# A change to a kernel

A Trainium2 kernel in raw Bass. Each change is traced through the code before it is run; then its result is given, and at the end why.

## The inputs

From the reference program:

~~~python
kernel_name = 'mk_vit_tower_cls_d1_tok_img768_r4_f1ec3d'
~~~

The reference program's inputs, by name, type and shape:

~~~text
x: float32 [64, 3, 96, 96]
cls_tok: float32 [1, 1, 192]
L0_tok_W: float32 [192, 768]
L0_tok_b: float32 [192]
L0_attn_qkv_w: float32 [576, 192]
L0_attn_qkv_b: float32 [576]
L0_attn_ln_g: float32 [192]
L0_attn_ln_b: float32 [192]
L0_ffn_f_know: float32 [128, 192, 128]
L0_ffn_r_know: float32 [128, 128, 192]
L0_ffn_W_fk: float32 [192, 64]
L0_ffn_b_fk: float32 [64]
L0_ffn_W_rk: float32 [192, 64]
L0_ffn_b_rk: float32 [64]
L0_ffn_emb_fk: float32 [128, 64]
L0_ffn_emb_rk: float32 [128, 64]
~~~

## The kernel

This version passes the check below. Parts that the changes do not touch are left out, as marked.

~~~python
import numpy as np
import concourse.bass as bass
from concourse import mybir
from contextlib import ExitStack
# ... lines 5 to 10 stand in the diff
AX = mybir.AxisListType
BATCH, CH, IMG, PATCH = 64, 3, 96, 16
HP = IMG // PATCH
TOK = HP * HP + 1
D = 192
DH = D // 2
# ... lines 17 to 23 left out
G_IMG = 8
GROUPS = BATCH // G_IMG
TILES = G_IMG // 2
SPAN = 64 + TOK
PAD = TOK + 2
SUB = G_IMG // 2 * CH * HP
LINE = PATCH * IMG
VG = 3
VGROUPS = HEADS // VG
VW = HD + 1
EXPERTS, RANK, DS, TOPK = 128, 128, 64, 4
TOKENS = BATCH * TOK
ROWS = 128
TTILES = -(-TOKENS // ROWS)
PTOK = TTILES * ROWS
# ... lines 39 to 45 stand in the diff
BODY = SB * RING
FIRST = 32
HELD = EXPERTS * FIRST
PER_TILE = ROWS // FIRST
FIXED = HELD // (BODY * ROWS)
MAX_BLOCKS = (SPREAD * ROWS * TOPK + EXPERTS * (ROWS - 1 - FIRST)) // ROWS
STEPS = -(-MAX_BLOCKS // BODY)
BLOCKS = STEPS * BODY
ALL_STEPS = FIXED + STEPS
# ... lines 55 to 63 stand in the diff
def ring_order():
    uses = [("pixels", 0, u) for u in range(4)]
    uses += [("project", 0, n) for n in range(2)] + [("pixels", 1, u) for u in range(4)]
    for g in range(GROUPS + 1):
        if g + 1 < GROUPS:
            uses += [("project", g + 1, n) for n in range(2)]
        uses += [("turned", t, 0) for t in tiles_of(g)]
        if g + 2 < GROUPS:
            uses += [("pixels", g + 2, u) for u in range(4)]
        uses += [("logits", t, 0) for t in tiles_of(g)]
# ... lines 74 to 80 stand in the diff
    ctx = ExitStack()
    with ctx:
        phase = [ctx]
        def sb(name, shape, dt=F32):
            return phase[0].enter_context(nc.sbuf_tensor(name, shape, dt))
        def sem(name):
            return ctx.enter_context(nc.semaphore(name))
        bank = [ctx.enter_context(nc.psum_tensor(f"bank{i}", [128, 512], F32)) for i in range(8)]
        h2_dram = nc.dram_tensor("h2_dram", [PTOK, D], F32, kind="Internal").ap()
        wide_dram = [nc.dram_tensor(f"wide_dram{b}", [SLOTS, D], F32, kind="Internal").ap() for b in range(2)]
        mid_dram = [nc.dram_tensor(f"mid_dram{b}", [SLOTS, RANK], F32, kind="Internal").ap() for b in range(2)]
        ident = sb("ident", [128, 128])
        ones = sb("ones", [128, 128])
        before = sb("before", [128, 128], BF16)
        after = sb("after", [128, 128], BF16)
        upto = sb("upto", [128, 128], BF16)
        ones_bf = sb("ones_bf", [128, 1], BF16)
        iota_n = sb("iota_n", [128, EXPERTS])
        iota_blk = sb("iota_blk", [128, BLOCKS])
        r_mat = sb("r_mat", [DH + 1, 2, 2 * EXPERTS])
        h2r = sb("h2r", [ROWS, TTILES, D])
        mv2 = sb("mv2", [ROWS, TTILES, 2])
# ... lines 103 to 110 left out
        owner = sb("owner", [1, 2, 2, BLOCKS], I32)
# ... lines 112 to 116 left out
        steps_used = sb("steps_used", [1, 2, 2], I32)
# ... lines 118 to 125 left out
        phase[0] = ExitStack()
# ... lines 127 to 138 left out
        emb_nrm = sb("emb_nrm", [128, 2, DS])
        embT = sb("embT", [DS, 2, EXPERTS])
        wr_nat = sb("wr_nat", [DH, 2, 2, DS])
        wrT = sb("wrT", [DS, 2, D])
        br_col = sb("br_col", [DS, 2])
# ... lines 144 to 174 stand in the diff
        rr = sb("rr", [128, TILES + 3])
        rt = sb("rt", [128, TILES + 3])
        top8 = [sb(f"top8_{i}", [ROWS, 2, 8]) for i in range(3)]
        idx8 = [sb(f"idx8_{i}", [ROWS, 2, 8], U32) for i in range(3)]
        nmax = [sb(f"nmax{i}", [ROWS, 2]) for i in range(3)]
# ... lines 180 to 184 left out
        phase[0] = ExitStack()
        diag = sb("diag", [128, 2, 128])
        phase[0].close()
        phase[0] = ctx
        pick = sb("pick", [ROWS, 2 * TOPK, EXPERTS])
# ... lines 190 to 194 left out
        base_b = sb("base_b", [128, 2 * EXPERTS])
# ... lines 196 to 199 left out
        phase[0] = ExitStack()
# ... lines 201 to 233 left out
        phase[0] = ExitStack()
        matrices = sb("matrices", [128, EXPERTS * 256])
        phase[0].close()
        phase[0] = ctx
# ... lines 238 to 245 left out
        consts = sem("consts")
# ... lines 247 to 250 left out
        dve_step = sem("dve_step")
# ... lines 252 to 283 left out
        scores_read = sem("scores_read")
# ... lines 285 to 288 left out
        o_read = sem("o_read")
# ... lines 290 to 301 left out
        exp_done = sem("exp_done")
        hot_ready = sem("hot_ready")
        rank_filled = sem("rank_filled")
        rank_copied = sem("rank_copied")
        hot_used = sem("hot_used")
# ... lines 307 to 314 stand in the diff
        t_filled = [sem(f"t_filled{p}") for p in range(4)]
        t_copied = [sem(f"t_copied{p}") for p in range(4)]
        y_filled = [sem(f"y_filled{p}") for p in range(4)]
        y_copied = [sem(f"y_copied{p}") for p in range(4)]
        y_stored = [[sem(f"y_stored{p}_{r}") for r in range(RING)] for p in range(4)]
        experts_done = [sem(f"experts_done{p}") for p in range(4)]
        gathered = [[sem(f"gathered{p}_{i}") for i in range(2)] for p in range(2)]
        mid_ready = sem("mid_ready")
        mid_out = [sem(f"mid_out{i}") for i in range(2)]
# ... lines 324 to 327 left out
        block = ctx.enter_context(nc.Block())
        lines_view = x.rearrange("b c (hp r) w -> (b c hp) (r w)", r=PATCH)
        f_view = f_know.rearrange("n (p j) r -> p n (j r)", j=2)
        r_view = r_know.rearrange("n r d -> r n d")
        @block.sync
        def _(sp):
            sp.sem_inc(stored, 1)
            for p in range(4):
                for r in range(RING):
                    if p == 0:
                        sp.sem_inc(y_stored[p][r], 1)
# ... lines 339 to 341 left out
            for lo, hi in ((0, 96), (96, SPAN)):
                sp.dma_start(tok_bias[lo:hi], tok_b.partition_broadcast(hi - lo)).then_inc(bias_loaded, 16)
# ... lines 344 to 347 left out
            for dst, src in (
# ... lines 349 to 357 left out
                sp.dma_start(dst, src, allow_slow_non_contiguous=True).then_inc(w_loaded, 16)
            sp.wait_ge(consts, 1)
# ... lines 360 to 368 left out
            def store_group(g):
                sp.wait_ge(h2_ready, TILES * (g + 1))
                for a in range(2):
                    rows = h2_dram[bass.ds(g * G_IMG * TOK, G_IMG * TOK), :]
                    view = rows.rearrange("(t a n) d -> n t a d", a=2, n=TOK)
                    for lo, hi in ((0, 32), (32, TOK)):
                        sp.dma_start(view[lo:hi, :, a, :], h2[64 * a + lo:64 * a + hi]).then_inc(stored, 16)
            def load_lines(g1):
                for s in range(2):
                    sp.wait_ge(patches_ready, 2 * (g1 - 1) + s + 1)
                    row = g1 * (2 * SUB) + s * SUB
                    sp.dma_start(lines[s][:], lines_view[bass.ds(row, SUB), :]).then_inc(lines_loaded[s], 16)
# ... lines 381 to 383 left out
            def reload(g):
# ... lines 385 to 387 left out
                lo, hi = READY[g], READY[g + 1]
                sp.dma_start(h2r[:, lo:hi, :], h2_tiles[:, lo:hi, :]).then_inc(h2r_loaded, 16)
            sp.wait_ge(tail_zeroed, 16)
            zero_slots(-1)
# ... lines 392 to 398 stand in the diff
                zero_slots(g)
                if g == GROUPS - 2:
                    sp.wait_ge(h_ready, 2 * GROUPS)
                    sp.wait_ge(ring_emptied, 2 + RING_USE["pixels", GROUPS - 1, 3] + 1)
# ... lines 403 to 405 left out
                    sp.wait_ge(scores_done, TILES * (GROUPS - 1))
                    load_f(range(2, 3))
                if g == GROUPS - 1:
                    sp.wait_ge(cat_ready, 2 * GROUPS)
                    sp.wait_ge(queries_filled, GROUPS)
                    sp.wait_ge(v_filled, 4 * GROUPS)
# ... lines 412 to 414 left out
            sp.wait_ge(res_used, GROUPS + 1)
            sp.wait_ge(stored, 64 * GROUPS + 1)
            load_f(range(4, EXPERTS // CHUNK))
            def load_rows(ph, s, r):
                layer, b = PHASES[ph]
                src, width = ((wide_dram[b], D), (mid_dram[b], RANK))[layer]
                rows = src[bass.ds((s * RING + r) * (SB * ROWS), SB * ROWS), :]
                sp.dma_start(xs[r][:, :, 0:width], rows.rearrange("(k p) d -> p k d", p=ROWS))\
                  .then_inc(xs_loaded[ph][r], 16)
            def load_r(n, landed):
                dst = matrices[:, n * CHUNK * D:(n + 1) * CHUNK * D].rearrange("p (n k) -> p n k", k=D)
                sp.dma_start(dst, r_view[:, n * CHUNK:(n + 1) * CHUNK, :]).then_inc(landed, 16)
            def expert_rows(ph, ahead):
                layer, b = PHASES[ph]
                out_width = (RANK, D)[layer]
                used = sp.value_load(steps_used[0:1, b, layer:layer + 1], min_val=FIXED + 1, max_val=ALL_STEPS)
                def store(s, r, copied):
                    sp.wait_ge(y_copied[ph], copied)
# ... lines 433 to 442 left out
                if ph == 1:
# ... lines 444 to 446 left out
                    for n in range(EARLY):
# ... lines 448 to 451 left out
                        if n == 0:
                            sp.wait_ge(y_filled[ph], half * RING)
# ... lines 454 to 458 left out
                else:
                    with sp.Fori(FIXED, ALL_STEPS) as s, sp.If(s < used):
# ... lines 461 to 463 left out
                for r in range(RING):
                    if ahead:
                        sp.wait_ge(t_filled[ph], used * RING + (r + 1))
                        load_rows(ph + 1, 0, r)
                    store(used - 1, r, used * RING + (r + 1))
            def expert_end(ph):
                layer, b = PHASES[ph]
                used = sp.value_load(steps_used[0:1, b, layer:layer + 1], min_val=FIXED + 1, max_val=ALL_STEPS)
                for r in range(RING):
                    sp.wait_ge(y_stored[ph][r], used * 16 + 1)
                    if ph < 3:
                        sp.sem_inc(y_stored[ph + 1][r], 1)
                sp.sem_inc(experts_done[ph], 1)
            def rows_of_second():
                sp.wait_ge(scattered[-1], 64 * (BATCHES[1][1] - BATCHES[1][0]))
            def mid_rows(b):
# ... lines 480 to 500 stand in the diff
            expert_end(3)
            for t in range(TTILES):
                n = ROWS if t < TTILES - 1 else LAST
                sp.wait_ge(rows_ready, t + 1)
                sp.dma_start(out[t * ROWS:t * ROWS + n, :], h2r[0:n, t, :]).then_inc(rows_out, 16)
            sp.wait_ge(rows_out, 16 * TTILES)
        @block.gpsimd
        def _(pool):
            step = [0]
            def link(ins):
                step[0] += 1
                ins.then_inc(pool_step, 1)
                pool.wait_ge(pool_step, step[0])
            pool.memset(zeros[:], 0.0).then_inc(consts, 1)
            link(pool.memset(ident[:], 0.0))
            link(pool.affine_select(out=ident[:], in_=ident[:], compare_op=ALU.not_equal, fill=1.0,
                                    base=0, pattern=[[-1, 128]], channel_multiplier=1))
            link(pool.iota(part_i[:], pattern=[[0, 1]], base=0, channel_multiplier=1))
            pool.memset(ones[:], 1.0).then_inc(consts, 1)
            def head_masks():
# ... lines 521 to 523 left out
                pool.affine_select(out=head_mask[:], in_=head_mask[:], compare_op=ALU.is_ge, fill=0.0,
                                   base=TOK - 1, pattern=[[TOK, VG], [0, VW]], channel_multiplier=-1)\
                    .then_inc(consts, 1)
# ... lines 527 to 541 left out
            def regroup(g1, s):
# ... lines 543 to 547 left out
                for half in range(HALVES):
                    w = LINE // HALVES
                    src = lines[s][:, half * w:(half + 1) * w].rearrange("q (r w c) -> q w r c", r=8, c=PATCH)
                    dst = patches[s][:, half].rearrange("q w (r c) -> q w r c", c=PATCH)
# ... lines 552 to 598 left out
            def scatter_x2(b, t):
                if t == BATCHES[b][0]:
                    pool.wait_ge(zeroed[b], 16 * len(ZEROED[b]))
                pool.wait_ge(slot_ready, t + 1)
                if b == 1:
                    pool.wait_ge(xb_ready, t - BATCHES[1][0] + 1)
                take(pool)
# ... lines 606 to 612 stand in the diff
                    scatter_x2(0, t)
            def gather(layer, b, t):
                i = t % 2
                for e in range(TOPK):
                    k = layer * TOPK + e
                    pool.indirect_dma_start(gat[i][:, e, :], None, wide_dram[b],
                                            bass.IndirectOffsetOnAxis(ap=slots[:, t, k:k + 1], axis=0))\
                        .then_inc(gathered[layer][i], 16)
            def scatter_mid(b, t):
                pool.wait_ge(mid_ready, t + 1)
                take(pool)
                for e in range(TOPK):
                    pool.indirect_dma_start(mid_dram[b],
                                            bass.IndirectOffsetOnAxis(ap=slots[:, t, TOPK + e:TOPK + e + 1], axis=0),
                                            comb[t % 2][:], None).then_inc(mid_out[t % 2], 16)
            for b, (lo, hi) in enumerate(BATCHES):
                for t in range(lo, hi):
# ... lines 630 to 651 left out
        def _(pe):
# ... lines 653 to 660 left out
            def room():
                if fills[0] >= 4:
                    pe.wait_ge(setup_ev, fills[0] - 3)
                return fill_banks[fills[0]]
# ... lines 665 to 753 left out
            def project(g, n):
# ... lines 755 to 757 left out
                if n < 2:
                    pe.wait_ge(ring_emptied, RING_USE["project", g, n] + 1)
                    dst = bank[RING_USE["project", g, n] % 2]
                else:
                    pe.wait_ge(pT_copied, TILES * g + 1)
                    dst = bank[7]
# ... lines 764 to 823 left out
            def route_transpose(t):
                u = RING_USE["turned", t, 0]
                pe.wait_ge(x2t_ready, t + 1)
                pe.wait_ge(ring_emptied, u + 1)
                src = x2b[:, t, :] if t < BATCHES[0][1] else x2t[t % 3][:]
                for j in range(2):
                    last = pe.transpose(bank[u % 2][0:DH, j * ROWS:(j + 1) * ROWS], src[:, j * DH:(j + 1) * DH], ident[:])
                last.then_inc(ring_filled, 1)
            def route_logits(t):
                u = RING_USE["logits", t, 0]
                pe.wait_ge(x2T_copied, t + 1)
                pe.wait_ge(ring_emptied, u + 1)
                pe.wait_ge(one_row, 1)
                pe.matmul(bank[u % 2][:, 0:256], x2T[t % 3][:, 0, :], r_mat[:, 0, :], start=True, stop=False)
                pe.matmul(bank[u % 2][:, 0:256], x2T[t % 3][0:DH, 1, :], r_mat[0:DH, 1, :], start=False, stop=True)\
                  .then_inc(ring_filled, 1)
            def ranks(t, mat, done):
                first = t in (BATCHES[0][0], BATCHES[1][0])
# ... lines 842 to 845 left out
            def ranks_before(t):
                pe.wait_ge(hot_ready, t + 1)
                if t == BATCHES[1][0]:
                    pe.wait_ge(plan_ev[0], 4)
                ranks(t, before, rank_filled)
            def ranks_after(t):
                pe.wait_ge(rank_copied, t + 1)
                ranks(t, after, hot_used)
            def plan(b, part):
                pe.wait_ge(plan_ev[b], part + 1)
                if part == 0:
                    for r in range(2):
                        last = pe.matmul(bank[3][:, r:r + 1], upto[:], nblk[:, r:r + 1], start=True, stop=True)
                elif part == 1:
                    for r in range(2):
                        last = pe.matmul(bank[3][:, r * 128:(r + 1) * 128], ones[:], diag[:, r, :], start=True, stop=True)
                else:
                    for r in range(2):
                        last = pe.matmul(bank[3][0:1, r * BLOCKS:(r + 1) * BLOCKS], ones_bf[:], passed[:, r, :],
                                         start=True, stop=True)
                last.then_inc(plan_ps, 1)
            def attention(g):
                more = GROUPS - 1 - g
                ts = tiles_of(g)
# ... lines 870 to 922 left out
            pe.wait_ge(consts, 2)
# ... lines 924 to 942 left out
            for j in range(TILES):
                embed(1, j, False)
                if j < 3:
                    router(j)
# ... lines 947 to 1042 stand in the diff
            act.sem_inc(pT_copied, 1)
            act.sem_inc(y_copied[0], RING)
            for p in range(4):
                act.sem_inc(t_copied[p], 2)
            act.wait_ge(consts, 1)
            for a, n, w in ((pixT[:].rearrange("p a b c d -> p (a b c) d"), HALVES * CH * G_IMG, 64),
                            (qk_pad[0][:], 2 * QUADS * G_IMG, PAD), (qk_pad[1][:], 2 * QUADS * G_IMG, PAD)):
                act.activation(a, zeros[:, None, 0:w].to_broadcast([128, n, w]), ACT.Copy)\
                   .then_inc(cleared, 1)
            act.wait_ge(cleared, 3)
            def pixels(g1):
                for u in range(4):
                    s, half = divmod(u, 2)
# ... lines 1056 to 1059 left out
                    src = bank[n % 2][:, 0:HP * SUB].rearrange("p (k b n) -> p k b n", k=CH, b=4)
                    dst = pixT[:, half, :, s * 4:(s + 1) * 4, 1:TOK]
                    act.activation(dst, src, ACT.Copy).then_inc(ring_emptied, 1)
            def copy_xnT(g):
                for f in range(2):
                    act.wait_ge(xn_transposed, 2 * g + f + 1)
                    src = bank[2 + 3 * f][0:DH, :].rearrange("p (k a n) -> p k a n", k=2, a=4)[:, :, :, 0:TOK]
                    act.activation(xnT[:, :, 4 * f:4 * f + 4, :], src, ACT.Copy).then_inc(xnT_copied, 1)
            def replicate(g):
                act.wait_ge(xnT_copied, 2 * (g + 1))
                act.activation(xnT_rep[:], xnT[:].rearrange("p k (i o) n -> p (k i) o n", o=1)
                               .to_broadcast([DH, 2 * G_IMG, VG, TOK]), ACT.Copy).then_inc(rep_ready, 1)
            def pad(g, m, copies=(0, 1)):
# ... lines 1073 to 1076 left out
                src = bank[n % 2][64 * (m % 2):64 * (m % 2) + 64, 0:G_IMG * TOK].rearrange("p (i n) -> p i n", n=TOK)
# ... lines 1078 to 1101 left out
            def route_x2(t):
                act.wait_ge(nb2_ready, READY.index(max(r for r in READY if r <= t)) + 1)
                if t < BATCHES[0][1]:
                    dst = x2b[:, t, :]
                else:
                    dst = x2t[t % 3][:]
                    if t >= BATCHES[0][1] + 3:
                        act.wait_ge(x2T_copied, t - 2)
                act.activation(dst, h2r[:, t, :], ACT.Identity, bias=nb2[:, t:t + 1], scale=rs2[:, t:t + 1])\
                   .then_inc(x2t_ready, 1)
            def route_T(t):
                u = RING_USE["turned", t, 0]
                act.wait_ge(ring_filled, u + 1)
                act.activation(x2T[t % 3][0:DH].rearrange("p j n -> p (j n)"), bank[u % 2][0:DH, 0:2 * ROWS], ACT.Copy)\
                   .then_inc(ring_emptied, 1)
                act.wait_ge(ring_emptied, u + 3)
                act.sem_inc(x2T_copied, 1)
            def route_logit(t):
                u = RING_USE["logits", t, 0]
                act.wait_ge(ring_filled, u + 1)
                if t >= 3:
                    act.wait_ge(top_ready, 2 * t - 4)
                act.activation(logit[t % 3][:].rearrange("p r n -> p (r n)"), bank[u % 2][:, 0:256], ACT.Copy)\
                   .then_inc(ring_emptied, 1)
                act.wait_ge(ring_emptied, u + 3)
                act.sem_inc(logit_ready, 1)
            def route_exp(t):
                i = t % 3
                act.wait_ge(nmax_ready, t + 1)
                if t in READY[1:]:
                    act.wait_ge(wt_step, 4 * READY.index(t))
                for r in range(2):
                    act.activation(escr[:, r, :], logit[i][:, r, :], ACT.Exp, bias=nmax[i][:, r:r + 1],
                                   accum_out=zsum[:, i, r:r + 1])
                    last = act.activation(etop[:, i, r, :], top8[i][:, r, 0:TOPK], ACT.Exp,
                                          bias=nmax[i][:, r:r + 1])
                last.then_inc(exp_done, 1)
                act.wait_ge(exp_done, t + 1)
            def route_rank(t):
                b = int(t >= BATCHES[1][0])
                act.wait_ge(rank_filled, t + 1)
                act.activation(rank[b][:, t - BATCHES[b][0], :], bank[3][:, 0:256], ACT.Copy).then_inc(rank_copied, 1)
            def attention(g):
                more = GROUPS - 1 - g
                ts = tiles_of(g)
# ... lines 1147 to 1159 left out
                for t in ts:
                    route_x2(t)
                if more > 0:
# ... lines 1163 to 1165 left out
                if more > 0:
                    pad(g + 1, 4)
                if n_old > 2:
                    route_rank(old[2])
                copy_pT(g, 3)
                if more > 0:
                    pad(g + 1, 3)
                    pad(g + 1, 2)
                if n_old > 2:
                    route_exp(old[2])
                for t in ts:
                    route_T(t)
                if more > 1:
                    pixels(g + 2)
                for t in ts:
                    route_logit(t)
# ... lines 1182 to 1188 stand in the diff
            act.wait_ge(weights_ready, 1)
            for m in (5, 4, 3, 2):
                pad(0, m)
            pixels(1)
            replicate(0)
# ... lines 1194 to 1247 stand in the diff
            step = [0]
            def link(ins):
                step[0] += 1
                ins.then_inc(dve_step, 1)
                dve.wait_ge(dve_step, step[0])
            dve.sem_inc(scores_read, 2)
            dve.sem_inc(o_read, 1)
# ... lines 1255 to 1271 left out
            dve.wait_ge(consts, 2)
# ... lines 1273 to 1293 left out
            def projections():
                for c in range(6):
                    b = got()
                    for j in range(2):
                        dst = w_qkT[:, j, c * DH:(c + 1) * DH] if c < 4 else w_vT[:, j, (c - 4) * DH:(c - 3) * DH]
# ... lines 1299 to 1363 left out
            def factors(g1, g2):
                ts = tiles_of(g2) if g2 is not None else []
# ... lines 1366 to 1386 left out
            def newton(columns):
                c0, c1, _ = columns
# ... lines 1389 to 1392 left out
            def keep_factors(columns):
                _, c1, ts = columns
                if ts:
                    lo, hi = ts[0], ts[-1] + 1
# ... lines 1397 to 1405 left out
            def values(g, f):
                mask = head_mask[:, None, :, 0:HD].to_broadcast([VG * TOK, 2 * VGROUPS, VG, HD])
                dve.wait_ge(v_filled, 4 * g + f + 1)
                src = bank[VALUE_BANK[f]][0:VG * TOK, 0:2 * D]
# ... lines 1410 to 1437 left out
            def queries(g):
                dve.wait_ge(queries_filled, g + 1)
                for m in range(2):
                    src = bank[7][64 * m:64 * m + 64, 0:G_IMG * TOK].rearrange("p (i n) -> p i n", n=TOK)
# ... lines 1442 to 1474 left out
            def attention(g, columns):
                more = GROUPS - 1 - g
                ts = tiles_of(g)
                old = tiles_of(g - 1)
                planned = bool(old) and old[-1] + 1 == BATCHES[0][1]
                parts = [(t, h) for t in SLOTTED.get(g, []) for h in range(2)]
# ... lines 1481 to 1574 left out
            def plan(b, part):
                if part == 0:
                    dve.wait_ge(hot_used, BATCHES[b][1])
                    cnt = bank[3][:, 0:256].rearrange("p (r n) -> p r n", r=2)
                    link(dve.tensor_tensor(diag[:], cnt, ident[:, None, :].to_broadcast([128, 2, 128]), ALU.mult))
                    link(dve.tensor_reduce(cum[:], diag[:], axis=AX.X, op=ALU.add))
                    link(dve.tensor_scalar(cnt_i[:], cum[:], float(ROWS - 1 - FIRST), None, ALU.add))
                    link(dve.tensor_scalar(nblk_i[:], cnt_i[:], 7, None, ALU.logical_shift_right))
                    dve.tensor_copy(nblk[:], nblk_i[:]).then_inc(plan_ev[b], 1)
                elif part == 1:
                    dve.wait_ge(plan_ev[b], 1)
                    dve.wait_ge(plan_ps, 3 * b + 1)
                    link(dve.tensor_copy(cum[:], bank[3][:, 0:2]))
                    link(dve.tensor_tensor(base_c[:], cum[:], nblk[:], ALU.subtract))
                    link(dve.tensor_scalar(base_c[:], base_c[:], float(ROWS), past_first[:, 0:1], ALU.mult, ALU.add))
                    for r in range(2):
                        last = dve.tensor_scalar(diag[:, r, :], ident[:], base_c[:, r:r + 1], None, ALU.mult)
                    last.then_inc(plan_ev[b], 1)
                elif part == 2:
                    dve.wait_ge(plan_ps, 3 * b + 2)
                    link(dve.tensor_copy(base_b[:], bank[3][:, 0:256]))
                    for r in range(2):
                        last = dve.tensor_scalar(passed[:, r, :], iota_blk[:], cum[:, r:r + 1], None, ALU.is_ge)
                    last.then_inc(plan_ev[b], 1)
                else:
                    dve.wait_ge(plan_ps, 3 * b + 3)
                    ended = bank[3][0:1, 0:2 * BLOCKS].rearrange("p (r n) -> p r n", r=2)
                    for r in range(2):
                        dve.tensor_scalar(owner[:, b, r, :], ended[:, r, :], float(EXPERTS - 1), float((256, D)[r]),
                                          ALU.min, ALU.mult)
                    link(dve.tensor_scalar(step_has[:], bank[3][0:1, 0:2 * BLOCKS].rearrange("p (r s n) -> p r s n", r=2, n=BODY)[:, :, :, 0],
                                           float(EXPERTS), None, ALU.is_lt))
                    if b == 1:
                        link(dve.tensor_scalar(half_has[:], bank[3][0:1, 0:BLOCKS].rearrange("p (s n) -> p s n", n=BODY)[:, :, 0],
                                               float(FREED), None, ALU.is_lt))
                        link(dve.tensor_reduce(half_f[:], half_has[:], axis=AX.X, op=ALU.add))
                        link(dve.tensor_scalar(half_used[:], half_f[:], float(FIXED), None, ALU.add))
                    link(dve.tensor_reduce(steps_f[:], step_has[:], axis=AX.X, op=ALU.add))
                    dve.tensor_scalar(steps_used[:, b, :], steps_f[:], float(FIXED), None, ALU.add).then_inc(plan_ev[b], 1)
# ... lines 1614 to 1687 left out
def kernel(**inputs):
# ... lines 1689 to 1692 left out
    for name in _INS:
        a = np.ascontiguousarray(inputs[name])
        arrays[f"in_{name}"] = a
        args.append(nc.dram_tensor(f"in_{name}", a.shape, mybir.dt.from_np(a.dtype), kind="ExternalInput").ap())
# ... lines 1697 to 1700 left out
~~~

## The check

Each version is built for the chip and then run in the instruction-level simulator with its race detector on. The run must end, and the outputs must be finite and agree with the reference within bounds. A version can fail by a data race, a semaphore race, a deadlock, NaN or inf, wrong values, a read of memory that it has not written, or a refusal by the build. The simulator fills memory that was never written with NaN and refuses most reads of bytes that still belong to an earlier tile.

## Change 1, to the kernel above

~~~diff
--- before.py
+++ after.py
@@ -5,6 +5,7 @@
 F32 = mybir.dt.float32
 BF16 = mybir.dt.bfloat16
 I32 = mybir.dt.int32
+I16 = mybir.dt.int16
 U32 = mybir.dt.uint32
 ALU = mybir.AluOpType
 ACT = mybir.ActivationFunctionType
@@ -39,7 +40,7 @@
 LAST = TOKENS - (TTILES - 1) * ROWS
 DONE = [TOKENS if g == GROUPS - 1 else (g + 1) * G_IMG * TOK for g in range(GROUPS)]
 READY = [0] + [DONE[g] // ROWS for g in range(GROUPS - 1)] + [TTILES]
-BATCHES = ((0, READY[5]), (READY[5], TTILES))
+BATCHES = ((0, READY[4]), (READY[4], TTILES))
 SPREAD = max(hi - lo for lo, hi in BATCHES)
 SB = 2
 RING = 4
@@ -55,9 +56,14 @@
 SLOTS = ALL_STEPS * BODY * ROWS
 PHASES = ((0, 0), (0, 1), (1, 0), (1, 1))
 VALUE_BANK = (4, 6, 2, 5)
-WARM = (12, 0, 24, 16)
+WARM = (0, 0, 24, 16)
+TURN_BANK = (6, 7)
+BESIDE_BANK = (2, 4, 5)
 CHUNK = 16
 FREED = EXPERTS // 2
+F_EARLY = 4
+PAIRS = -(-BATCHES[0][1] // 2)
+PAIR_ROWS = [64 * len(range(2 * n, min(2 * n + 2, BATCHES[0][1]))) for n in range(PAIRS)]
 EARLY = FREED * 256 // (CHUNK * D)
 def tiles_of(g):
     return list(range(READY[g - 1], READY[g])) if g >= 1 else []
@@ -74,7 +80,7 @@
     return {use: n for n, use in enumerate(uses)}
 ZEROED = ((-1, 0, 1), (2, 3, 4), (-1, 0, 1, 2), (3, 4, 5, 5))
 RING_USE = ring_order()
-SLOTTED = {7: list(range(BATCHES[0][1]))}
+SLOTTED = {6: list(range(5)), 7: list(range(5, BATCHES[0][1]))}
 SCATTERED = {g: SLOTTED.get(g, []) for g in range(GROUPS - 1)}
 def tower(nc, x, cls_tok, tok_w, tok_b, qkv_w, qkv_b, ln_g, ln_b,
           f_know, r_know, w_fk, b_fk, w_rk, b_rk, emb_fk, emb_rk, out):
@@ -144,31 +150,23 @@
         phase[0].close()
         phase[0] = ctx
         x2b = sb("x2b", [ROWS, SPREAD, D])
-        rank = []
         phase[0] = ExitStack()
-        rank.append(sb("rank0", [ROWS, BATCHES[0][1], 2 * EXPERTS]))
+        rank = [sb("rank0", [ROWS, BATCHES[0][1], 2 * EXPERTS], I16)]
         phase[0].close()
         phase[0] = ctx
-        rank0_room = sb("rank0_room", [ROWS, BATCHES[0][1], 2 * EXPERTS])
-        phase[0] = ExitStack()
-        rank.append(sb("rank1", [ROWS, BATCHES[1][1] - BATCHES[1][0], 2 * EXPERTS]))
-        phase[0].close()
+        xs = [sb(f"xs{r}", [ROWS, SB, D]) for r in range(RING)]
+        rank.append(sb("rank1", [ROWS, BATCHES[1][1] - BATCHES[1][0], 2 * EXPERTS], I16))
         phase[0] = ExitStack()
         gat = [sb(f"gat{i}", [ROWS, TOPK, D]) for i in range(2)]
         acc = [sb(f"acc{i}", [ROWS, 2, D]) for i in range(2)]
         comb = [sb(f"comb{i}", [ROWS, RANK]) for i in range(2)]
         phase[0].close()
         phase[0] = ctx
-        rank_room = sb("rank_room", [ROWS, 10, 2 * EXPERTS])
-        phase[0] = ExitStack()
         x2t = [sb(f"x2t{i}", [ROWS, D]) for i in range(3)]
         x2T = [sb(f"x2T{i}", [DH + 1, 2, ROWS]) for i in range(3)]
         logit = [sb(f"logit{i}", [ROWS, 2, EXPERTS]) for i in range(3)]
         escr = sb("escr", [ROWS, 2, EXPERTS])
         hot = [sb(f"hot{i}", [ROWS, 2, TOPK, EXPERTS], BF16) for i in range(3)]
-        phase[0].close()
-        phase[0] = ctx
-        xs = [sb(f"xs{r}", [ROWS, SB, D]) for r in range(RING)]
         os_ = [sb(f"os{i}", [ROWS, SB, D]) for i in range(RING)]
         xsT = [sb(f"xsT{i}", [128, SB * 256]) for i in range(2)]
         va = sb("va", [128, TILES + 3])
@@ -307,8 +305,9 @@
         plan_ps = sem("plan_ps")
         plan_ev = [sem(f"plan_ev{b}") for b in range(2)]
         slot_ready = sem("slot_ready")
-        scattered = [sem(f"scattered{t}") for t in range(BATCHES[0][1])] + [sem("scattered_rest")]
-        f_loaded = sem("f_loaded")
+        scattered = [sem(f"scattered{n}") for n in range(PAIRS)] + [sem("scattered_rest")]
+        f_early = sem("f_early")
+        f_late = [sem(f"f_late{n}") for n in range(EXPERTS // CHUNK - F_EARLY)]
         r_early = sem("r_early")
         r_late = [sem(f"r_late{n}") for n in range(EXPERTS // CHUNK - EARLY)]
         xs_loaded = [[sem(f"xs_loaded{p}_{r}") for r in range(RING)] for p in range(4)]
@@ -392,7 +391,8 @@
             def load_f(chunks):
                 for n in chunks:
                     dst = matrices[0:DH, n * CHUNK * 256:(n + 1) * CHUNK * 256].rearrange("p (n k) -> p n k", k=256)
-                    sp.dma_start(dst, f_view[:, n * CHUNK:(n + 1) * CHUNK, :]).then_inc(f_loaded, 16)
+                    sp.dma_start(dst, f_view[:, n * CHUNK:(n + 1) * CHUNK, :])\
+                      .then_inc(f_early if n < F_EARLY else f_late[n - F_EARLY], 16)
             for g in range(GROUPS):
                 if g + 3 < GROUPS:
                     load_lines(g + 3)
@@ -480,21 +480,19 @@
                 for i in range(2):
                     sp.wait_ge(mid_out[i], 64 * len(range(i, BATCHES[b][1], 2)))
             sp.wait_ge(plan_ev[0], 4)
-            for t in range(*BATCHES[0]):
-                sp.wait_ge(scattered[t], 64)
-            sp.wait_ge(plan_ev[1], 4)
+            for n in range(PAIRS):
+                sp.wait_ge(scattered[n], PAIR_ROWS[n])
             for r in range(RING):
                 load_rows(0, 0, r)
             expert_rows(0, rows_of_second)
             expert_end(0)
             expert_rows(1, None)
-            load_r(EARLY, r_late[0])
             expert_end(1)
+            for n in range(EXPERTS // CHUNK - EARLY):
+                load_r(EARLY + n, r_late[n])
             mid_rows(0)
             for r in range(RING):
                 load_rows(2, 0, r)
-            for n in range(1, EXPERTS // CHUNK - EARLY):
-                load_r(EARLY + n, r_late[n])
             expert_rows(2, lambda: mid_rows(1))
             expert_end(2)
             expert_rows(3, None)
@@ -606,7 +604,7 @@
                 for e in range(TOPK):
                     pool.indirect_dma_start(wide_dram[b], bass.IndirectOffsetOnAxis(ap=slots[:, t, e:e + 1], axis=0),
                                             x2b[:, t - BATCHES[b][0], :], None)\
-                        .then_inc(scattered[min(t, BATCHES[0][1])], 16)
+                        .then_inc(scattered[t // 2 if b == 0 else PAIRS], 16)
             for g in range(GROUPS - 1):
                 group(g, min(3, GROUPS - 1 - g))
                 for t in SCATTERED[g]:
@@ -947,96 +945,147 @@
             project_values(0, True)
             for g in range(GROUPS):
                 attention(g)
-            pe.wait_ge(consts, 4)
-            last_tiles, end_tiles = tiles_of(GROUPS - 1), tiles_of(GROUPS)
-            for t in end_tiles:
-                route_transpose(t)
-                if t - end_tiles[0] < len(last_tiles):
-                    ranks_before(last_tiles[t - end_tiles[0]])
-                    ranks_after(last_tiles[t - end_tiles[0]])
-            for t in end_tiles:
-                route_logits(t)
-            for t in end_tiles:
-                ranks_before(t)
-                ranks_after(t)
-            for part in range(3):
-                plan(1, part)
-            pe.wait_ge(o_read, TILES * GROUPS + 1)
-            pe.wait_ge(scores_read, TILES * GROUPS + 2)
+            def turned_rows(ph, s, r):
+                layer = PHASES[ph][0]
+                kp, parts = ((DH, 2), (RANK, 1))[layer]
+                pe.wait_ge(xs_loaded[ph][r], 16 * (s + 1))
+                pe.wait_ge(t_copied[ph], s * RING + r + 1)
+                for k in range(SB):
+                    for j in range(parts):
+                        src = xs[r][:, k, j:D:2] if layer == 0 else xs[r][:, k, 0:RANK]
+                        c = k * 256 + j * ROWS
+                        last = pe.transpose(bank[TURN_BANK[r % 2]][0:kp, c:c + ROWS], src, ident[:])
+                last.then_inc(t_filled[ph], 1)
+            def first_products(ph, s, r, out_bank, depth):
+                layer = PHASES[ph][0]
+                kp, parts, width, pitch = ((DH, 2, RANK, 256), (RANK, 1, D, D))[layer]
+                pe.wait_ge(t_copied[ph], s * RING + r + 3)
+                pe.wait_ge(y_copied[ph], s * RING + (RING + r + 1 - depth))
+                for k in range(SB):
+                    for j in range(parts):
+                        for q in range(PER_TILE):
+                            c = k * 256 + j * ROWS + q * FIRST
+                            n = ((s * RING + r) * SB + k) * PER_TILE + q
+                            at = n * pitch + j * ROWS
+                            last = pe.matmul(
+                                out_bank[q * FIRST:(q + 1) * FIRST, k * width:(k + 1) * width],
+                                xsT[r % 2][0:kp, c:c + FIRST], matrices[0:kp, at:at + width],
+                                start=j == 0, stop=j == parts - 1)
+                last.then_inc(y_filled[ph], 1)
+            def block_starts(ph, s):
+                layer, b = PHASES[ph]
+                _, starts = nc.values_load_multi_w_load_instructions(
+                    owner[0:1, b, layer, bass.ds((s - FIXED) * BODY, BODY)], engines=[mybir.EngineType.PE],
+                    min_val=0, max_val=(EXPERTS - 1) * (256, D)[layer],
+                    skip_runtime_bounds_check_because="owner is clamped to the experts where it is computed")
+                return starts
+            def products(ph, s, r, starts, depth):
+                layer = PHASES[ph][0]
+                kp, parts, width = ((DH, 2, RANK), (RANK, 1, D))[layer]
+                pe.wait_ge(t_copied[ph], s * RING + r + 3)
+                pe.wait_ge(y_copied[ph], s * RING + (RING + r + 1 - depth))
+                for k in range(SB):
+                    for j in range(parts):
+                        c = k * 256 + j * ROWS
+                        last = pe.matmul(
+                            bank[2 + r][:, k * width:(k + 1) * width], xsT[r % 2][0:kp, c:c + ROWS],
+                            matrices[0:kp, bass.ds(starts[r * SB + k] + j * ROWS, width)],
+                            start=j == 0, stop=j == parts - 1)
+                last.then_inc(y_filled[ph], 1)
+            def block_steps(ph, used, first, depth):
+                with pe.Fori(first, ALL_STEPS) as s, pe.If(s < used):
+                    starts = block_starts(ph, s)
+                    for r in range(RING):
+                        if r + 1 < RING:
+                            turned_rows(ph, s, r + 1)
+                        else:
+                            with pe.If(s + 1 < used):
+                                turned_rows(ph, s + 1, 0)
+                        products(ph, s, r, starts, depth)
+            def steps_of(ph):
+                layer, b = PHASES[ph]
+                return pe.value_load(steps_used[0:1, b, layer:layer + 1], min_val=FIXED + 1, max_val=ALL_STEPS)
+            def units(lo, hi):
+                for u in range(lo, hi):
+                    s, r = divmod(u, RING)
+                    turned_rows(0, *divmod(u + 1, RING))
+                    if u == 0:
+                        pe.wait_ge(f_early, 16 * F_EARLY)
+                    elif u % 2 == 0 and u >= 2 * F_EARLY:
+                        pe.wait_ge(f_late[u // 2 - F_EARLY], 16)
+                    first_products(0, s, r, bank[BESIDE_BANK[(u + 2) % 3]], 3)
+            def first_phase():
+                last_tiles, end_tiles = tiles_of(GROUPS - 1), tiles_of(GROUPS)
+                pe.wait_ge(consts, 4)
+                pe.wait_ge(o_read, TILES * GROUPS + 1)
+                pe.wait_ge(scores_read, TILES * GROUPS + 2)
+                pe.wait_ge(plan_ev[0], 4)
+                used = steps_of(0)
+                turned_rows(0, 0, 0)
+                units(0, 2)
+                ranks_before(last_tiles[0])
+                units(2, 3)
+                ranks_after(last_tiles[0])
+                ranks_before(last_tiles[1])
+                units(3, 4)
+                ranks_after(last_tiles[1])
+                ranks_before(last_tiles[2])
+                units(4, 5)
+                ranks_after(last_tiles[2])
+                for t in end_tiles:
+                    route_transpose(t)
+                units(5, 7)
+                for t in end_tiles:
+                    route_logits(t)
+                units(7, 10)
+                ranks_before(end_tiles[0])
+                units(10, 11)
+                ranks_after(end_tiles[0])
+                units(11, 12)
+                ranks_before(end_tiles[1])
+                units(12, 13)
+                ranks_after(end_tiles[1])
+                units(13, 14)
+                ranks_before(end_tiles[2])
+                units(14, 15)
+                ranks_after(end_tiles[2])
+                units(15, 16)
+                starts = block_starts(0, FIXED)
+                turned_rows(0, FIXED, 1)
+                products(0, FIXED, 0, starts, 3)
+                plan(1, 0)
+                turned_rows(0, FIXED, 2)
+                products(0, FIXED, 1, starts, 3)
+                plan(1, 1)
+                turned_rows(0, FIXED, 3)
+                products(0, FIXED, 2, starts, 3)
+                plan(1, 2)
+                with pe.If(FIXED + 1 < used):
+                    turned_rows(0, FIXED + 1, 0)
+                products(0, FIXED, 3, starts, 3)
+                block_steps(0, used, FIXED + 1, 3)
             def experts(ph):
-                layer, b = PHASES[ph]
-                parts = (2, 1)[layer]
-                kp = (DH, RANK)[layer]
-                width = (RANK, D)[layer]
-                used = pe.value_load(steps_used[0:1, b, layer:layer + 1], min_val=FIXED + 1, max_val=ALL_STEPS)
-                def transposed(s, r):
-                    pe.wait_ge(xs_loaded[ph][r], 16 * (s + 1))
-                    pe.wait_ge(t_copied[ph], s * RING + r + 1)
-                    for k in range(SB):
-                        for j in range(parts):
-                            src = xs[r][:, k, j:D:2] if layer == 0 else xs[r][:, k, 0:RANK]
-                            c = k * 256 + j * ROWS
-                            last = pe.transpose(bank[r % 2][0:kp, c:c + ROWS], src, ident[:])
-                    last.then_inc(t_filled[ph], 1)
-                def room(s, r):
-                    pe.wait_ge(t_copied[ph], s * RING + r + 3)
-                    pe.wait_ge(y_copied[ph], s * RING + r + 1)
-                def first_products(s, r):
-                    room(s, r)
-                    for k in range(SB):
-                        for j in range(parts):
-                            for q in range(PER_TILE):
-                                c = k * 256 + j * ROWS + q * FIRST
-                                n = ((s * RING + r) * SB + k) * PER_TILE + q
-                                at = n * (256, D)[layer] + j * ROWS
-                                last = pe.matmul(
-                                    bank[2 + r][q * FIRST:(q + 1) * FIRST, k * width:(k + 1) * width],
-                                    xsT[r % 2][0:kp, c:c + FIRST], matrices[0:kp, at:at + width],
-                                    start=j == 0, stop=j == parts - 1)
-                    last.then_inc(y_filled[ph], 1)
-                def products(s, r, starts):
-                    room(s, r)
-                    for k in range(SB):
-                        for j in range(parts):
-                            c = k * 256 + j * ROWS
-                            last = pe.matmul(
-                                bank[2 + r][:, k * width:(k + 1) * width], xsT[r % 2][0:kp, c:c + ROWS],
-                                matrices[0:kp, bass.ds(starts[r * SB + k] + j * ROWS, width)],
-                                start=j == 0, stop=j == parts - 1)
-                    last.then_inc(y_filled[ph], 1)
+                used = steps_of(ph)
                 for n in range(WARM[ph]):
                     pe.matmul(bank[7][:, 0:ROWS], ident[:], ones[:], start=True, stop=True)
                 if ph == 2:
                     pe.wait_ge(r_late[-1], 16)
-                transposed(0, 0)
+                turned_rows(ph, 0, 0)
                 for s in range(FIXED):
                     for r in range(RING):
-                        transposed(s + (r + 1) // RING, (r + 1) % RING)
-                        first_products(s, r)
-                with pe.Fori(FIXED, ALL_STEPS) as s, pe.If(s < used):
-                    _, starts = nc.values_load_multi_w_load_instructions(
-                        owner[0:1, b, layer, bass.ds((s - FIXED) * BODY, BODY)], engines=[mybir.EngineType.PE],
-                        min_val=0, max_val=(EXPERTS - 1) * (256, D)[layer],
-                        skip_runtime_bounds_check_because="owner is clamped to the experts where it is computed")
-                    for r in range(RING):
-                        if r + 1 < RING:
-                            transposed(s, r + 1)
-                        else:
-                            with pe.If(s + 1 < used):
-                                transposed(s + 1, 0)
-                        products(s, r, starts)
-            for ph in range(4):
-                if ph == 0:
-                    pe.wait_ge(plan_ev[1], 4)
-                    pe.wait_ge(f_loaded, 16 * (EXPERTS // CHUNK))
-                if ph == 2:
-                    pe.wait_ge(r_early, 16 * EARLY)
-                    for landed in r_late[:-1]:
-                        pe.wait_ge(landed, 16)
-                if ph == 3:
-                    for i in range(2):
-                        pe.wait_ge(mid_out[i], 64 * len(range(i, TTILES, 2)))
-                experts(ph)
+                        turned_rows(ph, s + (r + 1) // RING, (r + 1) % RING)
+                        first_products(ph, s, r, bank[2 + r], 4)
+                block_steps(ph, used, FIXED, 4)
+            first_phase()
+            pe.wait_ge(plan_ev[1], 4)
+            experts(1)
+            pe.wait_ge(r_early, 16 * EARLY)
+            for landed in r_late[:-1]:
+                pe.wait_ge(landed, 16)
+            experts(2)
+            for i in range(2):
+                pe.wait_ge(mid_out[i], 64 * len(range(i, TTILES, 2)))
+            experts(3)
         @block.scalar
         def _(act):
             act.sem_inc(ring_emptied, 2)
@@ -1182,7 +1231,7 @@
                 if more > 0:
                     replicate(g + 1)
                     quads(g + 1)
-                for t in ts[0:2] if more > 0 else ts:
+                for t in ts[0:2] if more > 0 else []:
                     route_exp(t)
             pixels(0)
             copy_xnT(0)
@@ -1194,54 +1243,91 @@
             quads(0)
             for g in range(GROUPS):
                 attention(g)
-            last_tiles, end_tiles = tiles_of(GROUPS - 1), tiles_of(GROUPS)
-            for t in end_tiles:
-                route_x2(t)
-            for t in end_tiles:
-                route_T(t)
-                if t - end_tiles[0] < len(last_tiles):
-                    route_rank(last_tiles[t - end_tiles[0]])
-            for t in end_tiles:
-                route_logit(t)
-            for t in end_tiles:
-                route_exp(t)
-                route_rank(t)
-            lo, hi = BATCHES[1]
-            for t in range(lo, hi):
+            def turned(ph, s, r):
+                kp, parts = ((DH, 2), (RANK, 1))[PHASES[ph][0]]
+                act.wait_ge(t_filled[ph], s * RING + (RING + r + 1))
+                src = bank[TURN_BANK[r % 2]][0:kp, :].rearrange("p (k c) -> p k c", k=SB)[:, :, 0:parts * ROWS]
+                dst = xsT[r % 2][0:kp, :].rearrange("p (k c) -> p k c", k=SB)[:, :, 0:parts * ROWS]
+                act.activation(dst, src, ACT.Copy).then_inc(t_copied[ph], 1)
+            def results(ph, s, r, out_bank):
+                width = (RANK, D)[PHASES[ph][0]]
+                act.wait_ge(y_filled[ph], s * RING + r + 1)
+                act.wait_ge(y_stored[ph][r], 16 * s + 1)
+                act.activation(os_[r][:, :, 0:width],
+                               out_bank[:, 0:SB * width].rearrange("p (k w) -> p k w", w=width), ACT.Copy)\
+                   .then_inc(y_copied[ph], 1)
+            def step(ph, s):
+                for r in range(RING):
+                    turned(ph, s, r)
+                    if r > 0:
+                        results(ph, s, r - 1, bank[2 + r - 1])
+                results(ph, s, RING - 1, bank[2 + RING - 1])
+            def second_rows(t):
+                lo = BATCHES[1][0]
                 if t - lo < BATCHES[0][1]:
-                    act.wait_ge(scattered[t - lo], 64)
+                    act.wait_ge(scattered[(t - lo) // 2], PAIR_ROWS[(t - lo) // 2])
                 act.activation(x2b[:, t - lo, :], h2r[:, t, :], ACT.Identity,
                                bias=nb2[:, t:t + 1], scale=rs2[:, t:t + 1]).then_inc(xb_ready, 1)
+            def units(lo, hi):
+                for u in range(lo, hi):
+                    turned(0, *divmod(u + 1, RING))
+                    results(0, *divmod(u, RING), bank[BESIDE_BANK[(u + 2) % 3]])
+            def first_phase():
+                last_tiles, end_tiles = tiles_of(GROUPS - 1), tiles_of(GROUPS)
+                turned(0, 0, 0)
+                units(0, 2)
+                route_rank(last_tiles[0])
+                route_exp(last_tiles[0])
+                units(2, 3)
+                route_rank(last_tiles[1])
+                route_exp(last_tiles[1])
+                units(3, 4)
+                route_rank(last_tiles[2])
+                route_exp(last_tiles[2])
+                for t in end_tiles:
+                    route_x2(t)
+                units(4, 5)
+                for t in end_tiles:
+                    route_T(t)
+                units(5, 7)
+                for t in end_tiles:
+                    route_logit(t)
+                for u, t in zip(range(7, 10), range(BATCHES[1][0], TTILES)):
+                    units(u, u + 1)
+                    second_rows(t)
+                route_exp(end_tiles[0])
+                route_rank(end_tiles[0])
+                units(10, 12)
+                route_exp(end_tiles[1])
+                route_rank(end_tiles[1])
+                units(12, 14)
+                route_exp(end_tiles[2])
+                route_rank(end_tiles[2])
+                units(14, 16)
+                turned(0, FIXED, 1)
+                for r in range(RING):
+                    results(0, FIXED, r, bank[2 + r])
+                    second_rows(BATCHES[1][0] + 3 + r)
+                    if r + 2 < RING:
+                        turned(0, FIXED, r + 2)
+                for t in range(BATCHES[1][0] + 3 + RING, TTILES):
+                    second_rows(t)
             def experts(ph):
                 layer, b = PHASES[ph]
-                parts = (2, 1)[layer]
-                kp = (DH, RANK)[layer]
-                width = (RANK, D)[layer]
                 used = act.value_load(steps_used[0:1, b, layer:layer + 1], min_val=FIXED + 1, max_val=ALL_STEPS)
-                def results(s, r):
-                    act.wait_ge(y_filled[ph], s * RING + r + 1)
-                    act.wait_ge(y_stored[ph][r], 16 * s + 1)
-                    act.activation(os_[r][:, :, 0:width],
-                                   bank[2 + r][:, 0:SB * width].rearrange("p (k w) -> p k w", w=width), ACT.Copy)\
-                       .then_inc(y_copied[ph], 1)
-                def step(s):
-                    for r in range(RING):
-                        act.wait_ge(t_filled[ph], s * RING + (RING + r + 1))
-                        src = bank[r % 2][0:kp, :].rearrange("p (k c) -> p k c", k=SB)[:, :, 0:parts * ROWS]
-                        dst = xsT[r % 2][0:kp, :].rearrange("p (k c) -> p k c", k=SB)[:, :, 0:parts * ROWS]
-                        act.activation(dst, src, ACT.Copy).then_inc(t_copied[ph], 1)
-                        if r > 0:
-                            results(s, r - 1)
-                    results(s, RING - 1)
-                for s in range(FIXED):
-                    step(s)
-                with act.Fori(FIXED, ALL_STEPS) as s, act.If(s < used):
-                    step(s)
+                if ph == 0:
+                    first_phase()
+                for s in range(FIXED if ph > 0 else 0):
+                    step(ph, s)
+                with act.Fori(FIXED + (ph == 0), ALL_STEPS) as s, act.If(s < used):
+                    step(ph, s)
                 if ph < 3:
                     act.wait_ge(y_copied[ph], used * RING + RING)
                     act.sem_inc(y_copied[ph + 1], RING)
+            act.wait_ge(plan_ev[0], 4)
+            experts(0)
             act.wait_ge(plan_ev[1], 4)
-            for ph in range(4):
+            for ph in range(1, 4):
                 experts(ph)
         @block.vector
         def _(dve):
~~~

### Trace

1. Hunks in order.
   - An I16 dtype is added.
   - BATCHES splits at READY[4]. WARM becomes (0,0,24,16). TURN_BANK (6,7), BESIDE_BANK (2,4,5), F_EARLY, PAIRS and PAIR_ROWS are new.
   - SLOTTED covers tiles 0-4 in group 6 and the rest in group 7.
   - SBUF overlays change: rank0 and rank1 become I16, xs lies over rank0, and gat/acc/comb lie over x2t, x2T, logit, escr and part of hot.
   - scattered is counted by pair of tiles. f_loaded becomes f_early and f_late.
   - SP drops its wait on plan_ev[1] before phase 0, and the late r loads move.
   - The Pool scatter increments `scattered[t // 2 if b == 0 else PAIRS]`.
   - PE interleaves phase 0 with the last routing tiles and plan(1, ...).
   - ACT is interleaved to match, and route_exp of the last tiles moves into its first_phase.

2. Constants. TOKENS = 64*37 = 2368, TTILES = 19, and READY = [0,2,4,6,9,11,13,16,19]. BATCHES = (0,9),(9,19) and SPREAD = 10. BODY = 8 and FIXED = 4096/1024 = 4. MAX_BLOCKS = 40+95 = 135, STEPS = 17, BLOCKS = 136, ALL_STEPS = 21. last_tiles are 13,14,15 and end_tiles are 16,17,18. The plan row in bank 3 needs 272 columns, under 512.

3. Pair semaphores. PAIRS = 5 and PAIR_ROWS = [128,128,128,128,64]. Each tile issues four scatters of 16, so a full pair gives 128 and tile 8 alone gives 64. Waits take the full sum, so no partial count can satisfy one. In second_rows, t-lo = 8 waits on scattered[4] for 64. t-lo = 9 uses x2b row 9, which batch 0 never wrote. The counts agree.

4. Space. Before: x2b 8448, rank rooms 11264+10240, and then max(15616, 12288+4096) = 16384, for 46336 bytes. After: 7680 + xs 6144 + rank1 5120 + routing buffers 15616 + os 6144 + xsT 4096 = 44800 bytes. The total shrinks.

5. Is xs over rank0 ordered? rank0 is 9*512 = 4608 bytes, under xs0 to xs2. SP loads xs only after `sp.wait_ge(scattered[n], PAIR_ROWS[n])` for every pair. Each scatter follows `pool.wait_ge(slot_ready, t + 1)`. The slot code that reads rank0 is left out, but the visible chain is consistent. For gat over x2t to hot, the order of Pool's gathers after its scatters is in omitted lines. ACT's I16 write is to SBUF, so the PSUM write-dtype rule does not apply. Ranks are at most 1280, within 16 bits.

6. f chunks. A unit spans 8 experts and a chunk 16. Units 0-7 use chunks 0-3 after `f_early, 16 * F_EARLY`. Unit 8 waits f_late[0], and unit 14 waits f_late[3]. Phase-0 products with dynamic experts come after unit 15, with all chunks waited for.

7. PSUM for the static units. Unit u uses BESIDE_BANK[(u+2)%3]: unit 0 bank 5, unit 1 bank 2, unit 2 bank 4, unit 3 bank 5 again. y_copied[0] starts at 4. Unit 3 waits for s*4+(4+3+1-3) = 5, meaning unit 0's result is copied. Units 13,14,15 use banks 2,4,5. Bank 3 keeps the running rank sums, banks 0/1 serve the routing ring and 6/7 the turns. During units 0-15 the sets are disjoint.

8. After unit 15, `products(0, FIXED, r, starts, 3)` writes `bank[2 + r]`. For r=0 that is bank 2, with wait y_copied >= 16+2 = 18, so 14 results are copied and unit 13 is free. For r=2, bank 4 needs 20, or 16 results, covering unit 14. For r=3, bank 5 needs 21, covering unit 15. For r=1 the bank is 3, the one plan(1, ...) uses.

9. Does anything order PE's r=1 products against DVE on bank 3? PE issues `plan(1, 0)`, writing bank[3][:, 0:2] and incrementing plan_ps to 4. Then come `turned_rows(0, FIXED, 2)` and `products(0, FIXED, 1, starts, 3)`, which writes bank[3][:, 0:256] with width 128 and k = 0,1. DVE part 1 waits for plan_ps 3*1+1 = 4 and then runs `dve.tensor_copy(cum[:], bank[3][:, 0:2])`. PE's waits between are xs_loaded[0][2] >= 80 (SP), t_copied[0] >= 19 and then >= 20 (ACT), and y_copied[0] >= 19 (ACT). t_copied 20 is reached by ACT's turned(0, FIXED, 1), placed before any wait tied to this plan step. xs_loaded comes from SP, whose old `wait_ge(plan_ev[1], 4)` was removed. The wait for plan_ev[1] >= 2 stands only in plan(1,1), after the products. No edge from the DVE read to this PE write exists in the printed chain.

10. The other side of the same bank. Right after those products PE runs `plan(1, 1)`, whose only wait is `pe.wait_ge(plan_ev[b], part + 1)`, that is plan_ev[1] >= 2. It writes bank[3][:, 0:256] with start=True. ACT reads the products by `results(0, FIXED, r, bank[2 + r])` for r=1 after y_filled[0] >= 18. PE does not wait for y_copied to reach 22 before plan(1,1). Plan_ev comes from DVE, whose printed part 1 never waits on ACT. So PE may overwrite the products before or while ACT copies them. The Trainium skill's PSUM page says that two engines on one bank and quadrant at once collide, a matmul write against a ScalarE or VectorE read included, and that hardware does not arbitrate.

11. Could the PE queue save it? In-order matmul completion orders only PE's own writes. It does not hold PE back for the DVE or ACT reader. The suspicion of step 9 stands, and step 10 is a second pair.

12. Deadlock. route_exp(13..15) now runs after phase-0 units, which need the slots of tile 8. If DVE waited for exp_done of tile 13 before those slots, a cycle would arise, but those DVE lines are left out. The earlier pattern already lets old[2]'s exp run a group later, after its rank, so no cycle is shown. PE needs hot_ready 14 after units 0-1, and ACT has matching turned and results calls there, so these two advance together.

13. Weighing: the pair accounting, space, f loads and beside banks hold. Bank 3 is shared by plan(1, ...) and the r=1 products of step FIXED, with neither reader ordered before the next writer. This happens on every run, because these lines are unconditional. The forecast is that the race detector reports bank 3, with damaged values only a later consequence. A hang through omitted DVE lines is the lesser alternative.

Verdict before the run: it fails with a data race (chance of passing: 7 in 100).

### Result

The version failed with a data race.

~~~text
PsumBankConflict: PSUM bank conflict (core 0): DVE READ(bank3) and the earlier PE WRITE(bank3) both use PSUM bank 3, partitions 0-31, and nothing orders them: the earlier instruction is PE instruction #1822 and engine DVE is only synchronized with PE instructions through #1816.
Prior Instruction I-5449 :  PE Matmult out=[dt.float32@bank3_set:[[512, 128], [1, 128]]] in=[dt.float32@matrices_set:R[PE_tmp_5447][[32768, 96], [1, 128]], dt.float32@xsT1_set+128:[[512, 96], [1, 128]]] start_tensor_calc=False stop_tensor_calc=True tile_size=(128, 128) tile_position=(0, 0) 
Current Instruction I-10094 : DVE TensorCopy wait:S[plan_ps]>=4 out=[dt.float32@cum_set:[[2, 128], [1, 2]]] in=[dt.float32@bank3_set:[[512, 128], [1, 2]]]  update:S[dve_step]++1
~~~

## Trying a fix

Steps 9 and 10 found it: write #1822 is the `k = 0`, `j = 1` matmul of `products(0, FIXED, 1, starts, 3)`; the DVE copy after `plan_ps` 4 knows PE only through #1816. This repair separates expert outputs from bank 3, including `block_steps` and ACT's matching reads.

~~~diff
--- before.py
+++ after.py
@@ -60,4 +60,5 @@
 TURN_BANK = (6, 7)
 BESIDE_BANK = (2, 4, 5)
+OUT_BANK = (2, 1, 4, 5)
 CHUNK = 16
 FREED = EXPERTS // 2
@@ -989,5 +990,5 @@
                         c = k * 256 + j * ROWS
                         last = pe.matmul(
-                            bank[2 + r][:, k * width:(k + 1) * width], xsT[r % 2][0:kp, c:c + ROWS],
+                            bank[OUT_BANK[r]][:, k * width:(k + 1) * width], xsT[r % 2][0:kp, c:c + ROWS],
                             matrices[0:kp, bass.ds(starts[r * SB + k] + j * ROWS, width)],
                             start=j == 0, stop=j == parts - 1)
@@ -1075,5 +1076,5 @@
                     for r in range(RING):
                         turned_rows(ph, s + (r + 1) // RING, (r + 1) % RING)
-                        first_products(ph, s, r, bank[2 + r], 4)
+                        first_products(ph, s, r, bank[OUT_BANK[r]], 4)
                 block_steps(ph, used, FIXED, 4)
             first_phase()
@@ -1261,6 +1262,6 @@
                     turned(ph, s, r)
                     if r > 0:
-                        results(ph, s, r - 1, bank[2 + r - 1])
-                results(ph, s, RING - 1, bank[2 + RING - 1])
+                        results(ph, s, r - 1, bank[OUT_BANK[r - 1]])
+                results(ph, s, RING - 1, bank[OUT_BANK[RING - 1]])
             def second_rows(t):
                 lo = BATCHES[1][0]
@@ -1307,5 +1308,5 @@
                 turned(0, FIXED, 1)
                 for r in range(RING):
-                    results(0, FIXED, r, bank[2 + r])
+                    results(0, FIXED, r, bank[OUT_BANK[r]])
                     second_rows(BATCHES[1][0] + 3 + r)
                     if r + 2 < RING:
~~~

Bank 3 stays with the ranks and the plan. Bank 1 is free by then: ACT waits for its own `ring_emptied` increments after each `route_logit`, and PE's `y_copied` waits for later units follow those. Its next use waits for 19 results, covering the previous one. No count or SBUF size changes. The remaining risk is a fault hidden behind this one, in left-out DVE or Pool lines or the rank and gather overlays. Chance of passing: 82 in 100.

The patched version passed the check.

The run confirms that, with expert products off bank 3, the simulator reports no race; the patched version was not run on a chip. The patch cures the fault without a new wait, and the interleaving stays. It also covers `block_steps`. "Steps 9 and 10 found it" is too wide: the message names step 9's pair alone. Moving phases 1 to 3 to bank 1 goes beyond the fault, and no run tested it alone.

## Why change 1 failed

The rule that decides comes from the message and from the Trainium skill's PSUM page: two engines' accesses to one bank and quadrant must be ordered, since hardware does not arbitrate. Before the change, `pe.wait_ge(plan_ev[1], 4)` preceded phase 0 and kept its products behind DVE's plan reads. A chip is exposed to a collision, or to counts overwritten before DVE reads them (not run).

The trace in hindsight. The trace's forecast was right. Step 9 decided it, and its values 4, 80, 19, 20 and 19 recount correctly. Step 10's second pair, PE `plan(1, 1)` against ACT's copy of the r = 1 products, is likely real from the printed waits but is not in the message; the patched version lacks it, because those products moved to bank 1. Steps 5 and 12 rested on left-out DVE and Pool lines. The patched version's pass settles, for the simulator, the doubts over the rank0 and gat overlays and over a deadlock; it does not settle them for a chip.

To carry over. When a phase is moved ahead of a wait and interleaved with other work on the same engine, list every PSUM bank both use and find, for each reader on another engine, the wait that holds back the next matmul into that bank. A bank formula such as `bank[2 + r]` that was safe behind the old wait needs to be expanded for each r.
